# A change to a kernel

A Trainium2 kernel in raw Bass. Each change is traced through the code before it is run; then its result is given, and at the end why.

## The inputs

From the reference program:

~~~python
kernel_name = 'mk_xattn_ffn_d1_seqx_r8_05dd63'
~~~

The reference program's inputs, by name, type and shape:

~~~text
x: float32 [4, 256, 128]
ctx_1024: float32 [4, 256, 128]
mask_BxS2_bf1: bool [4, 256]
L0_xattn_g_x: float32 [128]
L0_xattn_b_x: float32 [128]
L0_xattn_g_l: float32 [128]
L0_xattn_b_l: float32 [128]
L0_xattn_Wq: float32 [128, 1024]
L0_xattn_Wkv: float32 [128, 2048]
L0_xattn_Wout: float32 [1024, 128]
L0_xattn_g_o: float32 [128]
L0_xattn_b_o: float32 [128]
L0_ffn_centroids: float32 [64, 128]
L0_ffn_expert_biases: float32 [64]
L0_ffn_Ws_up: float32 [128, 64]
L0_ffn_Ws_down: float32 [64, 128]
L0_ffn_W_up: float32 [64, 128, 64]
L0_ffn_W_down: float32 [64, 64, 128]
~~~

## The kernel

This version passes the check below. Parts that the changes do not touch are left out, as marked.

~~~python
from contextlib import ExitStack
import concourse.bass as bass
from concourse import mybir
F32 = mybir.dt.float32
F32R = mybir.dt.float32r
F16 = mybir.dt.float16
U8 = mybir.dt.uint8
ALU = mybir.AluOpType
ACT = mybir.ActivationFunctionType
AX_X = mybir.AxisListType.X
P = 128
EPS = 1e-5
COMBINE_EPS = 1e-8
TOP_K = 8
MASKED = -1e30
LEAST = -3.0e38
RANGE16 = 4096.0
def xattn_moe(nc, x, ctx_in, mask, g_x, b_x, g_l, b_l, wq, wkv, wout, g_o, b_o,
              centroids, expert_biases, ws_up, ws_down, w_up, w_down, out):
    B, S, D = x.shape
    T = B * S
    NT = T // P
    KEYS = 2 * S
    KT = KEYS // P
    QT = S // P
    DH = 64
    INNER = wq.shape[1]
    PAIRS = INNER // (2 * DH)
    SCALE = DH ** -0.5
    E, _, FF = w_up.shape
    FT = E * FF // P
    TILES = 2 * QT
    assert D == P and TILES == 4 and KEYS == 512
    stack = ExitStack()
    with stack:
        def sem(name):
            return stack.enter_context(nc.semaphore(name))
# ... lines 38 to 44 left out
                offset += (size + 31) // 32 * 32
            return made, offset
        base = (nc.sbuf_base + 31) // 32 * 32
        (ident, one16, ident16, zeros16, cols, stats, mv, rs, tmp, neg_max, p_sum, p_scaled, p_rinv,
         ), top = lay(base, [
            ("ident", [P, P], F32), ("one16", [P, P], F16), ("ident16", [P, P], F16), ("zeros16", [P, 512], F16),
            ("cols", [P, 4], F32), ("stats", [P, 2 * NT, 6], F32), ("mv", [P, 2 * NT, 2], F32),
            ("rs", [P, 2 * NT], F32), ("tmp", [P, 2, 2 * NT], F32),
            ("neg_max", [P, TILES], F32), ("p_sum", [P, TILES], F32), ("p_scaled", [P, TILES], F32), ("p_rinv", [P, TILES], F32),
        ])
        late_base = top
        (w_all, kv_hi, kv_lo, q_hi, q_lo), top = lay(top, [
            ("w_all", [P, PAIRS, 6, P], F32R),
            ("kv_hi", [P, B, KEYS], F32R), ("kv_lo", [P, B, KEYS], F32R),
            ("q_hi", [P, 2, T], F32R), ("q_lo", [P, 2, T], F32R),
        ])
        late_end = top
        (m_st, wo_st, v_st, mask_add), top = lay(top, [
            ("m_st", [P, 4, P], F32R), ("wo_st", [P, 2, P], F32R),
            ("v_st", [P, B, KT, P], F32), ("mask_add", [P, B, KEYS], F32),
        ])
        v_base = top
        (v_all,), top = lay(top, [("v_all", [P, B * KT, INNER], F32)])
        v_end = top
        step_base = top
        (tok, x_in, kvT, wqT, wkT), end1 = lay(step_base, [
            ("tok", [P, B, KT, P], F32), ("x_in", [P, NT, P], F32), ("kvT", [P, B, KEYS], F32),
            ("wqT", [P, PAIRS, P], F32), ("wkT", [P, PAIRS, 2, P], F32),
        ])
# ... lines 74 to 80 left out
        (wq_s, wkv_s, wv_hi, wv_lo, wo_s, mask_u8), end1 = lay(raw_base, [
            ("wq_s", [P, INNER], F32), ("wkv_s", [P, 2 * INNER], F32),
            ("wv_hi", [P, INNER], F32R), ("wv_lo", [P, INNER], F32R),
            ("wo_s", [P, PAIRS, P], F32), ("mask_u8", [P, B, S], U8),
        ])
# ... lines 86 to 111 left out
        ps = stack.enter_context(nc.psum_tensor("ps", [P, 8, 512], F32))
        OUT_BANK, SCORE_BANK, T_BANK, AV_BANK, Q_BANK = 0, 2, 4, 6, 7
        U_BANK, CW_BANK, Y_BANK = 2, 6, 0
        s_x, s_ctx, s_cols, s_mask = sem("s_x"), sem("s_ctx"), sem("s_cols"), sem("s_mask")
        s_wq, s_wkv, s_wo = sem("s_wq"), sem("s_wkv"), sem("s_wo")
        s_late = sem("s_late")
        s_wup, s_wdn = sem("s_wup"), sem("s_wdn")
        s_mst, s_wst = sem("s_mst"), sem("s_wst")
        s_vst = [sem(f"s_vst{b}") for b in range(B)]
        s_pool = sem("s_pool")
        s_dve = sem("s_dve")
        s_var, s_std = sem("s_var"), sem("s_std")
        s_tok = sem("s_tok")
        s_tp = sem("s_tp")
        s_wT = sem("s_wT")
        s_kvT, s_kvhi, s_kvlo = sem("s_kvT"), sem("s_kvhi"), sem("s_kvlo")
        s_m, s_mhi, s_mlo = sem("s_m"), sem("s_mhi"), sem("s_mlo")
        s_wvhi, s_wvlo = sem("s_wvhi"), sem("s_wvlo")
        s_wohi, s_wolo = sem("s_wohi"), sem("s_wolo")
        s_v, s_vact, s_vdve = sem("s_v"), sem("s_vact"), sem("s_vdve")
        s_maskadd = sem("s_maskadd")
        s_held = sem("s_held")
        s_score, s_masked, s_exp = sem("s_score"), sem("s_masked"), sem("s_exp")
        s_scaled, s_rinv = sem("s_scaled"), sem("s_rinv")
        s_phi, s_plo, s_pT, s_pTsb = sem("s_phi"), sem("s_plo"), sem("s_pT"), sem("s_pTsb")
        s_av, s_aohi, s_aolo, s_wout = sem("s_av"), sem("s_aohi"), sem("s_aolo"), sem("s_wout")
        s_q, s_qhi, s_qlo = sem("s_q"), sem("s_qhi"), sem("s_qlo")
# ... lines 139 to 153 left out
        def row(v):
            return v.rearrange("(a d) -> a d", a=1)
        def col(v):
            return v.rearrange("(d a) -> d a", a=1)
        block = stack.enter_context(nc.Block())
        @block.sync
        def _(sp):
            sp.dma_start(x_in[:, :, :], x.rearrange("b (q p) d -> p (b q) d", p=P)).then_inc(s_x, 16)
            for b in range(B):
                sp.dma_start(tok[:, b, 0:QT, :],
                             ctx_in[b, :, :].rearrange("(q p) d -> p q d", p=P)).then_inc(s_ctx, 16)
            for i, v in enumerate((g_x, b_x, g_l, b_l)):
                sp.dma_start(cols[:, i:i + 1], col(v)).then_inc(s_cols, 16)
            sp.dma_start(mask_u8[:, :, :],
                         mask.rearrange("(o b) s -> o b s", o=1).broadcast_to([P, B, S])).then_inc(s_mask, 16)
            def stage_m(pair):
                sp.dma_start(m_st[:, :, :].bitcast(F32), w_all[:, bass.ds(pair, 1), 0:4, :]
                             .rearrange("p a k c -> p (a k) c").bitcast(F32)).then_inc(s_mst, 16)
            def stage_wo(pair):
                sp.dma_start(wo_st[:, :, :].bitcast(F32), w_all[:, bass.ds(pair, 1), 4:6, :]
                             .rearrange("p a k c -> p (a k) c").bitcast(F32)).then_inc(s_wst, 16)
            def stage_v(pair, b):
                sp.dma_start(v_st[:, b, :, :], v_all[:, b * KT:(b + 1) * KT, bass.ds(pair * P, P)])\
                    .then_inc(s_vst[b], 16)
            sp.wait_ge(s_mlo, PAIRS // 2)
            stage_m(0)
            sp.wait_ge(s_wolo, 1)
            stage_wo(0)
            for b in range(B):
                sp.wait_ge(s_vact, (b + 1) * KT)
                sp.wait_ge(s_vdve, (b + 1) * KT)
                stage_v(0, b)
            with sp.Fori(0, PAIRS - 1) as pr:
                sp.wait_ge(s_q, (pr + 1) * 4)
                stage_m(pr + 1)
                for b in range(B):
                    sp.wait_ge(s_av, pr * B + (b + 2))
                    stage_v(pr + 1, b)
                sp.wait_ge(s_wout, pr * B + (B + 1))
                stage_wo(pr + 1)
            for b in range(B):
                sp.wait_ge(s_vst[b], 16 * PAIRS)
            sp.dma_start(x_res[:, :, :], x.rearrange("b (q p) d -> p (b q) d", p=P)).then_inc(s_late, 16)
            sp.dma_start(go_row[:, :], row(g_o).broadcast_to([P, P])).then_inc(s_late, 16)
            sp.dma_start(bo_row[:, :], row(b_o).broadcast_to([P, P])).then_inc(s_late, 16)
            sp.dma_start(bias_row[:, :], row(expert_biases).broadcast_to([P, E])).then_inc(s_late, 16)
            sp.dma_start(cent[:, :], centroids).then_inc(s_late, 16)
            sp.dma_start(wsu[:, :], ws_up).then_inc(s_late, 16)
            sp.dma_start(wsd[:, :], ws_down).then_inc(s_late, 16)
            for half in range(2):
                sp.wait_ge(s_y, half + 1)
                sp.dma_start(out.rearrange("b (q p) d -> p (b q) d", p=P)[:, 4 * half:4 * half + 4, :],
                             y_out[:, 4 * half:4 * half + 4, :]).then_inc(s_out, 16)
            sp.wait_ge(s_out, 32)
        LATE = 16 * 7
# ... lines 209 to 278 left out
            split_down(FT - 1, 1, 2 * FT - 1)
        @block.scalar
        def _(act):
            act.dma_start(wkv_s[:, :], wkv).then_inc(s_wkv, 16)
            act.dma_start(wq_s[:, :], wq).then_inc(s_wq, 16)
            act.dma_start(wo_s[:, :, :], wout.rearrange("(r p) d -> p r d", p=P)).then_inc(s_wo, 16)
            for n in range(2):
                act.wait_ge(s_var, n + 1)
                width = (2 * NT, NT)[n]
                act.activation(rs[:, 0:width], tmp[:, 0, 0:width], ACT.Sqrt).then_inc(s_std, 1)
            act.wait_ge(s_wkv, 16)
            act.activation(wv_hi[:, :], wkv_s[:, INNER:2 * INNER], ACT.Copy).then_inc(s_wvhi, 1)
            act.wait_ge(s_wo, 16)
            act.activation(w_all[:, :, 4, :], wo_s[:, :, :], ACT.Copy).then_inc(s_wohi, 1)
            for g in range(PAIRS // 2):
                act.wait_ge(s_m, g + 1)
                act.activation(w_all[:, 2 * g:2 * g + 2, 0:2, :],
                               ps[:, SCORE_BANK + g, :].rearrange("p (r k c) -> p r k c", r=2, k=2),
                               ACT.Copy).then_inc(s_mhi, 1)
            act.wait_ge(s_cols, 64)
            for b in range(B):
                act.wait_ge(s_tp, 5 + b)
                for part in range(2):
                    act.activation(kvT[:, b, part * S:(part + 1) * S],
                                   ps[:, AV_BANK + b % 2, part * S:(part + 1) * S], ACT.Identity,
                                   bias=cols[:, 2 * part + 1:2 * part + 2],
                                   scale=cols[:, 2 * part:2 * part + 1]).then_inc(s_kvT, 1)
            def exp(k, t, guard=True):
                act.wait_ge(s_masked, k + 1)
                if guard:
                    act.wait_ge(s_plo, k - (TILES - 1))
                act.activation(prob[:, t, :], sc[:, t % 2, :], ACT.Exp, bias=neg_max[:, t:t + 1],
                               scale=-1.0, accum_out=p_sum[:, t:t + 1]).then_inc(s_exp, 1)
            def evac_t(k, step, t):
                act.wait_ge(s_pT, k + 1)
# ... lines 314 to 316 left out
                act.activation(probT[:, head, :, qt * P:(qt + 1) * P],
                               ps[:, T_BANK + t % 2, :].rearrange("p (k c) -> p k c", k=KT),
                               ACT.Copy).then_inc(s_pTsb, 1)
            def ao_high(step):
                act.wait_ge(s_av, step + 2)
                act.wait_ge(s_wout, step + 1)
                act.activation(ao_hi[:, :], ps[:, AV_BANK, 0:S], ACT.Copy).then_inc(s_aohi, 1)
            def q_high(c, quarter):
                act.wait_ge(s_q, c + 1)
                head, half = quarter % 2, quarter // 2
                act.activation(q_hi[:, head, half * 512:(half + 1) * 512], ps[:, Q_BANK, :],
                               ACT.Copy).then_inc(s_qhi, 1)
            for c in range(4):
                q_high(c, c)
            for t in range(TILES):
                exp(t, t, guard=False)
            for n in range(0, 2 * B * KT, 2):
                act.wait_ge(s_v, n + 1)
                act.activation(v_all[:, n // 2, 0:512], ps[:, T_BANK + n % 4, :], ACT.Copy)\
                    .then_inc(s_vact, 1)
            def pair_body(pr, last):
                for b in range(B):
                    step = pr * B + b
                    k = pr * (B * TILES) + b * TILES
                    more = not (last and b == B - 1)
                    evac_t(k, step, 0)
                    for t in range(1, TILES):
                        evac_t(k + t, step, t)
                        if more:
                            exp(k + (TILES + t - 1), t - 1)
                    if more:
                        exp(k + (2 * TILES - 1), TILES - 1)
                    if not last:
                        q_high(pr * 4 + (4 + b), b)
                    ao_high(step)
# ... lines 352 to 413 left out
        def _(pe):
            def three(o, a_hi, a_lo, b_hi, b_lo, start=True, stop=True):
                skip = not (start and stop)
                pe.matmul(o, a_hi, b_hi, start=start, stop=False, skip_group_check=skip)
                pe.matmul(o, a_hi, b_lo, start=False, stop=False, skip_group_check=skip)
                return pe.matmul(o, a_lo, b_hi, start=False, stop=stop, skip_group_check=skip)
            pe.wait_ge(s_pool, 8)
            for g, (w, loaded) in enumerate(((wkv_s, s_wkv), (wkv_s, s_wkv), (wq_s, s_wq), (wq_s, s_wq))):
                pe.wait_ge(loaded, 16)
                for j in range(4):
                    r = 4 * (g % 2) + j
                    mm = pe.transpose(ps[:, SCORE_BANK + g, j * P:(j + 1) * P], w[:, r * P:(r + 1) * P],
                                      ident[:, :])
                mm.then_inc(s_tp, 1)
            pe.wait_ge(s_wT, 6)
            for g in range(PAIRS // 2):
                for j in range(2):
                    r = 2 * g + j
                    mm = pe.matmul(ps[:, SCORE_BANK + g, j * 256:(j + 1) * 256], wqT[:, r, :],
                                   wkT[:, r, :, :], start=True, stop=True)
                mm.then_inc(s_m, 1)
            for b in range(B):
                pe.wait_ge(s_tok, b + 1)
                if b >= 2:
                    pe.wait_ge(s_kvT, 2 * (b - 1))
                for j in range(KT):
                    mm = pe.transpose(ps[:, AV_BANK + b % 2, j * P:(j + 1) * P], tok[:, b, j, :],
                                      ident[:, :])
                mm.then_inc(s_tp, 1)
            for n in range(2):
                mm = pe.matmul(ps[:, OUT_BANK + n, :], zeros16[:, 0:P], zeros16[:, :], start=True, stop=True)
            mm.then_inc(s_wout, 1)
            def queries(c, quarter):
                head, half = quarter % 2, quarter // 2
                rows = slice(2 * half, 2 * half + 2)
                three(ps[:, Q_BANK, :].rearrange("p (b s) -> p b s", b=2),
                      m_st[:, head, :], m_st[:, 2 + head, :],
                      kv_hi[:, rows, S:2 * S], kv_lo[:, rows, S:2 * S]).then_inc(s_q, 1)
            def scores(b, t):
                head, qt = t // QT, t % QT
                at = b * S + qt * P
                three(ps[:, SCORE_BANK + t % 2, :], q_hi[:, head, at:at + P], q_lo[:, head, at:at + P],
                      kv_hi[:, b, :], kv_lo[:, b, :]).then_inc(s_score, 1)
            pe.wait_ge(s_kvlo, B)
            pe.wait_ge(s_mst, 16)
            for c in range(4):
                if c:
                    pe.wait_ge(s_qlo, c)
                queries(c, c)
            pe.wait_ge(s_qlo, 4)
            pe.wait_ge(s_mlo, PAIRS // 2)
            for t in range(TILES):
                if t >= 2:
                    pe.wait_ge(s_masked, t - 1)
                scores(0, t)
            pe.wait_ge(s_wvlo, 1)
            for n in range(2 * B * KT):
                if n >= 4:
                    pe.wait_ge(s_vdve if n % 2 else s_vact, n // 2 - 1)
                b, j, half = n // (2 * KT), n // 2 % KT, n % 2
                cut = slice(half * 512, (half + 1) * 512)
                three(ps[:, T_BANK + n % 4, :], kv_hi[:, b, j * P:(j + 1) * P], kv_lo[:, b, j * P:(j + 1) * P],
                      wv_hi[:, cut], wv_lo[:, cut]).then_inc(s_v, 1)
            pe.wait_ge(s_vact, B * KT)
            pe.wait_ge(s_vdve, B * KT)
            pe.sem_inc(s_av, 1)
            def transpose_p(k, t):
                pe.wait_ge(s_plo, k + 1)
                pe.wait_ge(s_pTsb, k + 1)
# ... lines 483 to 503 left out
            def pair_body(pr, first, last):
                for b in range(B):
                    step = pr * B + b
                    k = pr * (B * TILES) + b * TILES
                    more = not (last and b == B - 1)
                    for t in range(TILES):
                        transpose_p(k + t, t)
                        if t == 1 and not (first and b == 0):
                            if b == 1:
                                pe.wait_ge(s_wst, pr * 16 + 16)
                            project(step - 1, (b - 1) % B)
                        if more:
                            pe.wait_ge(s_masked, k + (TILES + t - 1))
                            if t == 0 and b == B - 1:
                                pe.wait_ge(s_qlo, pr * 4 + 6)
                            if t == 0 and b == 1:
                                pe.wait_ge(s_qlo, pr * 4 + 4)
                            scores((b + 1) % B, t)
                    if not last:
                        pe.wait_ge(s_mst, pr * 16 + 32)
                        pe.wait_ge(s_qlo, pr * 4 + (4 + b))
                        queries(pr * 4 + (4 + b), b)
                    attend(pr, step, b)
# ... lines 527 to 617 left out
        def _(dve):
            count = [0]
            def chain(ins):
                ins.then_inc(s_dve, 1)
                count[0] += 1
            def chained():
                dve.wait_ge(s_dve, count[0])
            chain(dve.memset(mask_add[:, :, S:KEYS], 0.0))
            dve.wait_ge(s_mask, 16)
            dve.tensor_scalar(mask_add[:, :, 0:S], mask_u8[:, :, :], -MASKED, MASKED, ALU.mult, ALU.add)\
               .then_inc(s_maskadd, 1)
            def inverse_std(w, done):
                dve.wait_ge(*done)
                chain(dve.reciprocal(rs[:, 0:w], rs[:, 0:w]))
                chained()
                chain(dve.tensor_tensor(tmp[:, 1, 0:w], rs[:, 0:w], rs[:, 0:w], ALU.mult))
                chained()
                chain(dve.tensor_tensor(tmp[:, 1, 0:w], tmp[:, 1, 0:w], tmp[:, 0, 0:w], ALU.mult))
                chained()
                chain(dve.tensor_scalar(tmp[:, 1, 0:w], tmp[:, 1, 0:w], -0.5, 1.5, ALU.mult, ALU.add))
                chained()
                chain(dve.tensor_tensor(rs[:, 0:w], rs[:, 0:w], tmp[:, 1, 0:w], ALU.mult))
                chained()
            def moments(tiles):
                for j, tile in enumerate(tiles):
                    chain(dve.bn_stats(stats[:, j, :], tile))
                chained()
                for j in range(len(tiles)):
                    chain(dve.bn_aggr(mv[:, j, :], stats[:, j, :]))
                chained()
            def normalise(o, tile, j):
                return dve.tensor_scalar(o, tile, mv[:, j, 0:1], rs[:, j:j + 1], ALU.subtract, ALU.mult)
            latents = [tok[:, b, QT + q, :] for b in range(B) for q in range(QT)]
            contexts = [tok[:, b, q, :] for b in range(B) for q in range(QT)]
            raw = [x_in[:, j, :] for j in range(NT)]
            dve.wait_ge(s_x, 16)
            dve.wait_ge(s_ctx, 16 * B)
            moments(raw + contexts)
            dve.tensor_scalar(tmp[:, 0, :], mv[:, :, 1], EPS, None, ALU.add).then_inc(s_var, 1)
            dve.wait_ge(s_pool, 5)
            for g in range(2):
                dve.wait_ge(s_tp, g + 1)
                for head in range(2):
                    cut = slice(head * DH, (head + 1) * DH)
                    dve.tensor_copy(wkT[cut, 4 * g:4 * g + 4, head, :],
                                    ps[cut, SCORE_BANK + g, :].rearrange("p (r c) -> p r c", r=4))\
                       .then_inc(s_wT, 1)
            for g in range(2):
                dve.wait_ge(s_tp, g + 3)
                dve.tensor_copy(wqT[:, 4 * g:4 * g + 4, :],
                                ps[:, SCORE_BANK + 2 + g, :].rearrange("p (r c) -> p r c", r=4))\
                   .then_inc(s_wT, 1)
            inverse_std(2 * NT, (s_std, 1))
            for j in range(NT):
                chain(normalise(latents[j], raw[j], j))
            for j in range(NT):
                chain(normalise(contexts[j], contexts[j], NT + j))
            chained()
            moments(latents)
            dve.tensor_scalar(tmp[:, 0, 0:NT], mv[:, 0:NT, 1], EPS, None, ALU.add).then_inc(s_var, 1)
            inverse_std(NT, (s_std, 2))
            for b in range(B):
                chain(normalise(latents[2 * b], latents[2 * b], 2 * b))
                normalise(latents[2 * b + 1], latents[2 * b + 1], 2 * b + 1).then_inc(s_tok, 1)
            for g in range(PAIRS // 2):
                dve.wait_ge(s_mhi, g + 1)
                dve.tensor_tensor(w_all[:, 2 * g:2 * g + 2, 2:4, :],
                                  ps[:, SCORE_BANK + g, :].rearrange("p (r k c) -> p r k c", r=2, k=2),
                                  w_all[:, 2 * g:2 * g + 2, 0:2, :].bitcast(F32), ALU.subtract)\
                   .then_inc(s_mlo, 1)
            for b in range(B):
                dve.wait_ge(s_kvT, 2 * (b + 1))
                dve.tensor_copy(kv_hi[:, b, :], kvT[:, b, :]).then_inc(s_kvhi, 1)
                dve.wait_ge(s_kvhi, b + 1)
                dve.tensor_tensor(kv_lo[:, b, :], kvT[:, b, :], kv_hi[:, b, :].bitcast(F32), ALU.subtract)\
                   .then_inc(s_kvlo, 1)
            def mask_scores(k, t, guard=True):
                dve.wait_ge(s_score, k + 1)
                if guard:
                    dve.wait_ge(s_exp, k - 1)
                dve.sem_inc(s_held, 1)
                return dve.tensor_tensor_reduce(sc[:, t % 2, :], ps[:, SCORE_BANK + t % 2, :],
                                                mask_now, -SCALE, -LEAST, ALU.add, ALU.min,
                                                neg_max[:, t:t + 1]).then_inc(s_masked, 1)
            def invert(kk, t):
                dve.wait_ge(s_exp, kk * 2 + 2)
                dve.tensor_scalar(p_scaled[:, t:t + 2], p_sum[:, t:t + 2], 1.0 / RANGE16, None, ALU.mult)\
                   .then_inc(s_scaled, 1)
                dve.wait_ge(s_scaled, kk + 1)
                dve.reciprocal(p_rinv[:, t:t + 2], p_scaled[:, t:t + 2]).then_inc(s_rinv, 1)
            def split_low(k, t):
                dve.wait_ge(s_phi, k + 1)
                dve.scalar_tensor_tensor(out=p_lo[:, t, :], in0=prob[:, t, :], scalar=p_rinv[:, t:t + 1],
                                         in1=p_hi[:, t, :], op0=ALU.mult, op1=ALU.subtract)\
                   .then_inc(s_plo, 1)
            def ao_low(step):
                dve.wait_ge(s_aohi, step + 1)
                dve.tensor_tensor(ao_lo[:, :], ps[:, AV_BANK, 0:S], ao_hi[:, :].bitcast(F32),
                                  ALU.subtract).then_inc(s_aolo, 1)
            def q_low(c, quarter):
                dve.wait_ge(s_qhi, c + 1)
                head, half = quarter % 2, quarter // 2
                cut = slice(half * 512, (half + 1) * 512)
                dve.tensor_tensor(q_lo[:, head, cut], ps[:, Q_BANK, :], q_hi[:, head, cut].bitcast(F32),
                                  ALU.subtract).then_inc(s_qlo, 1)
            for c in range(4):
                q_low(c, c)
            dve.wait_ge(s_maskadd, 1)
            chained()
            mask_now = mask_add[:, 0, :]
            for t in range(TILES):
                mask_scores(t, t, guard=t >= 2)
                if t % 2:
                    invert(t // 2, t - 1)
            dve.wait_ge(s_wvhi, 1)
            dve.tensor_tensor(wv_lo[:, :], wkv_s[:, INNER:2 * INNER], wv_hi[:, :].bitcast(F32),
                              ALU.subtract).then_inc(s_wvlo, 1)
            dve.wait_ge(s_wohi, 1)
            dve.tensor_tensor(w_all[:, :, 5, :], wo_s[:, :, :], w_all[:, :, 4, :].bitcast(F32),
                              ALU.subtract).then_inc(s_wolo, 1)
            for t in range(2):
                split_low(t, t)
            for n in range(1, 2 * B * KT, 2):
                dve.wait_ge(s_v, n + 1)
                dve.tensor_copy(v_all[:, n // 2, 512:1024], ps[:, T_BANK + n % 4, :]).then_inc(s_vdve, 1)
            def pair_body(pr, last):
                nonlocal mask_now
                for b in range(B):
                    step = pr * B + b
                    k = pr * (B * TILES) + (b + 1) * TILES
                    kk = pr * (B * 2) + (b + 1) * 2
                    more = not (last and b == B - 1)
                    mask_now = mask_add[:, (b + 1) % B, :]
                    for t in range(2):
                        if more:
                            mask_scores(k + t, t)
                        split_low(k - (2 - t), t + 2)
                    if more:
                        mask_scores(k + 2, 2)
                        invert(kk, 0)
                        mask_scores(k + 3, 3)
                        split_low(k, 0)
                        invert(kk + 1, 2)
                        split_low(k + 1, 1)
                    if not last:
                        q_low(pr * 4 + (4 + b), b)
                    ao_low(step)
            dve.sem_inc(s_aolo, 1)
            with dve.Fori(0, PAIRS - 1) as pr:
                pair_body(pr, False)
            pair_body(PAIRS - 1, True)
            dve.wait_ge(s_wout, PAIRS * B + 1)
            dve.tensor_copy(outT[:, 0:512], ps[:, OUT_BANK, :]).then_inc(s_outT, 1)
            dve.wait_ge(s_late, LATE)
            dve.tensor_copy(wsu_hi[:, :], wsu[:, :]).then_inc(s_sw, 1)
# ... lines 773 to 868 left out
INPUTS = ["x", "ctx_1024", "mask_BxS2_bf1", "L0_xattn_g_x", "L0_xattn_b_x", "L0_xattn_g_l", "L0_xattn_b_l",
# ... lines 870 to 872 left out
def kernel(**inputs):
# ... lines 874 to 878 left out
    for name in INPUTS:
# ... lines 880 to 883 left out
        args.append(nc.dram_tensor("in_" + name, a.shape, mybir.dt.from_np(a.dtype), kind="ExternalInput").ap())
    shape = inputs["x"].shape
    args.append(nc.dram_tensor("out_0", shape, F32, kind="ExternalOutput").ap())
# ... lines 887 to 890 left out
~~~

## The check

Each version is built for the chip and then run in the instruction-level simulator with its race detector on. The run must end, and the outputs must be finite and agree with the reference within bounds. A version can fail by a data race, a semaphore race, a deadlock, NaN or inf, wrong values, a read of memory that it has not written, or a refusal by the build. The simulator fills memory that was never written with NaN and refuses most reads of bytes that still belong to an earlier tile.

## Change 1, to the kernel above

~~~diff
--- before.py
+++ after.py
@@ -45,11 +45,11 @@
                 offset += (size + 31) // 32 * 32
             return made, offset
         base = (nc.sbuf_base + 31) // 32 * 32
-        (ident, one16, ident16, zeros16, cols, stats, mv, rs, tmp, neg_max, p_sum, p_scaled, p_rinv,
+        (ident, one16, ident16, zeros16, cols, stats, mv, rs, shift, tmp, neg_max, p_sum, p_scaled, p_rinv,
          ), top = lay(base, [
             ("ident", [P, P], F32), ("one16", [P, P], F16), ("ident16", [P, P], F16), ("zeros16", [P, 512], F16),
             ("cols", [P, 4], F32), ("stats", [P, 2 * NT, 6], F32), ("mv", [P, 2 * NT, 2], F32),
-            ("rs", [P, 2 * NT], F32), ("tmp", [P, 2, 2 * NT], F32),
+            ("rs", [P, 2 * NT], F32), ("shift", [P, 2 * NT], F32), ("tmp", [P, 2, 2 * NT], F32),
             ("neg_max", [P, TILES], F32), ("p_sum", [P, TILES], F32), ("p_scaled", [P, TILES], F32), ("p_rinv", [P, TILES], F32),
         ])
         late_base = top
@@ -112,8 +112,15 @@
         ps = stack.enter_context(nc.psum_tensor("ps", [P, 8, 512], F32))
         OUT_BANK, SCORE_BANK, T_BANK, AV_BANK, Q_BANK = 0, 2, 4, 6, 7
         U_BANK, CW_BANK, Y_BANK = 2, 6, 0
+        V_BANKS = (0, 1, 6, 7)
+        CHUNKS = 2 * B * KT
+        between = {7: ["q0"], 8: ["q1"], 9: ["q2"], 10: ["q3"], 13: ["s0"], 14: ["s1", "x0"], 16: ["x1"],
+                   17: ["s2", "i0"], 18: ["s3", "x2"], 20: ["x3"], 21: ["lo0"], 22: ["i2"], 23: ["lo1"],
+                   26: ["lo2"]}
+        OPENING = [item for n in range(CHUNKS) for item in [f"v{n}"] + between.get(n, [])]
+        OPENING = [(item.rstrip("0123456789"), int(item.lstrip("vqsxilo"))) for item in OPENING]
         s_x, s_ctx, s_cols, s_mask = sem("s_x"), sem("s_ctx"), sem("s_cols"), sem("s_mask")
-        s_wq, s_wkv, s_wo = sem("s_wq"), sem("s_wkv"), sem("s_wo")
+        s_wq, s_wk, s_wv, s_wo = sem("s_wq"), sem("s_wk"), sem("s_wv"), sem("s_wo")
         s_late = sem("s_late")
         s_wup, s_wdn = sem("s_wup"), sem("s_wdn")
         s_mst, s_wst = sem("s_mst"), sem("s_wst")
@@ -121,8 +128,9 @@
         s_pool = sem("s_pool")
         s_dve = sem("s_dve")
         s_var, s_std = sem("s_var"), sem("s_std")
-        s_tok = sem("s_tok")
-        s_tp = sem("s_tp")
+        s_tok, s_tokc = sem("s_tok"), sem("s_tokc")
+        s_shift = sem("s_shift")
+        s_tp, s_kvtp = sem("s_tp"), sem("s_kvtp")
         s_wT = sem("s_wT")
         s_kvT, s_kvhi, s_kvlo = sem("s_kvT"), sem("s_kvhi"), sem("s_kvlo")
         s_m, s_mhi, s_mlo = sem("s_m"), sem("s_mhi"), sem("s_mlo")
@@ -158,10 +166,15 @@
         block = stack.enter_context(nc.Block())
         @block.sync
         def _(sp):
-            sp.dma_start(x_in[:, :, :], x.rearrange("b (q p) d -> p (b q) d", p=P)).then_inc(s_x, 16)
-            for b in range(B):
-                sp.dma_start(tok[:, b, 0:QT, :],
-                             ctx_in[b, :, :].rearrange("(q p) d -> p q d", p=P)).then_inc(s_ctx, 16)
+            def load_tokens(half):
+                for b in (2 * half, 2 * half + 1):
+                    sp.dma_start(x_in[:, QT * b:QT * (b + 1), :],
+                                 x[b, :, :].rearrange("(q p) d -> p q d", p=P)).then_inc(s_x, 16)
+                for b in (2 * half, 2 * half + 1):
+                    sp.dma_start(tok[:, b, 0:QT, :],
+                                 ctx_in[b, :, :].rearrange("(q p) d -> p q d", p=P)).then_inc(s_ctx, 16)
+            load_tokens(0)
+            load_tokens(1)
             for i, v in enumerate((g_x, b_x, g_l, b_l)):
                 sp.dma_start(cols[:, i:i + 1], col(v)).then_inc(s_cols, 16)
             sp.dma_start(mask_u8[:, :, :],
@@ -175,7 +188,7 @@
             def stage_v(pair, b):
                 sp.dma_start(v_st[:, b, :, :], v_all[:, b * KT:(b + 1) * KT, bass.ds(pair * P, P)])\
                     .then_inc(s_vst[b], 16)
-            sp.wait_ge(s_mlo, PAIRS // 2)
+            sp.wait_ge(s_mlo, 1)
             stage_m(0)
             sp.wait_ge(s_wolo, 1)
             stage_wo(0)
@@ -279,30 +292,70 @@
             split_down(FT - 1, 1, 2 * FT - 1)
         @block.scalar
         def _(act):
-            act.dma_start(wkv_s[:, :], wkv).then_inc(s_wkv, 16)
+            act.dma_start(wkv_s[:, 0:INNER], wkv[:, 0:INNER]).then_inc(s_wk, 16)
             act.dma_start(wq_s[:, :], wq).then_inc(s_wq, 16)
+            act.dma_start(wkv_s[:, INNER:2 * INNER], wkv[:, INNER:2 * INNER]).then_inc(s_wv, 16)
             act.dma_start(wo_s[:, :, :], wout.rearrange("(r p) d -> p r d", p=P)).then_inc(s_wo, 16)
-            for n in range(2):
-                act.wait_ge(s_var, n + 1)
-                width = (2 * NT, NT)[n]
-                act.activation(rs[:, 0:width], tmp[:, 0, 0:width], ACT.Sqrt).then_inc(s_std, 1)
-            act.wait_ge(s_wkv, 16)
-            act.activation(wv_hi[:, :], wkv_s[:, INNER:2 * INNER], ACT.Copy).then_inc(s_wvhi, 1)
-            act.wait_ge(s_wo, 16)
-            act.activation(w_all[:, :, 4, :], wo_s[:, :, :], ACT.Copy).then_inc(s_wohi, 1)
-            for g in range(PAIRS // 2):
+            def root(half):
+                act.wait_ge(s_var, half + 1)
+                act.activation(rs[:, half * NT:(half + 1) * NT], tmp[:, 0, half * NT:(half + 1) * NT], ACT.Sqrt)\
+                    .then_inc(s_std, 1)
+            def evac_wk(g):
+                act.wait_ge(s_tp, g + 1)
+                for head in range(2):
+                    cut = slice(head * DH, (head + 1) * DH)
+                    act.activation(wkT[cut, 4 * g:4 * g + 4, head, :],
+                                   ps[cut, SCORE_BANK + g, :].rearrange("p (r c) -> p r c", r=4),
+                                   ACT.Copy).then_inc(s_wT, 1)
+            def evac_wq(g):
+                act.wait_ge(s_tp, g + 3)
+                act.activation(wqT[:, 4 * g:4 * g + 4, :],
+                               ps[:, SCORE_BANK + 2 + g, :].rearrange("p (r c) -> p r c", r=4),
+                               ACT.Copy).then_inc(s_wT, 1)
+            def normalise_context(b):
+                if b % 2 == 0:
+                    act.wait_ge(s_shift, b // 2 + 1)
+                for q in range(QT):
+                    j = b // 2 * NT + 4 + b % 2 * QT + q
+                    ins = act.activation(tok[:, b, q, :], tok[:, b, q, :], ACT.Identity,
+                                         bias=shift[:, j:j + 1], scale=rs[:, j:j + 1])
+                    ins.then_inc(s_tokc, 1)
+            def m_high(g):
                 act.wait_ge(s_m, g + 1)
                 act.activation(w_all[:, 2 * g:2 * g + 2, 0:2, :],
                                ps[:, SCORE_BANK + g, :].rearrange("p (r k c) -> p r k c", r=2, k=2),
                                ACT.Copy).then_inc(s_mhi, 1)
-            act.wait_ge(s_cols, 64)
-            for b in range(B):
-                act.wait_ge(s_tp, 5 + b)
+            def evac_tokens(b):
+                act.wait_ge(s_kvtp, b + 1)
                 for part in range(2):
                     act.activation(kvT[:, b, part * S:(part + 1) * S],
                                    ps[:, AV_BANK + b % 2, part * S:(part + 1) * S], ACT.Identity,
                                    bias=cols[:, 2 * part + 1:2 * part + 2],
                                    scale=cols[:, 2 * part:2 * part + 1]).then_inc(s_kvT, 1)
+            root(0)
+            act.wait_ge(s_pool, 5)
+            evac_wk(0)
+            root(1)
+            evac_wk(1)
+            normalise_context(0)
+            normalise_context(1)
+            evac_wq(0)
+            evac_wq(1)
+            normalise_context(2)
+            normalise_context(3)
+            act.wait_ge(s_cols, 64)
+            evac_tokens(0)
+            evac_tokens(1)
+            act.wait_ge(s_wv, 16)
+            act.activation(wv_hi[:, :], wkv_s[:, INNER:2 * INNER], ACT.Copy).then_inc(s_wvhi, 1)
+            m_high(0)
+            m_high(1)
+            m_high(2)
+            m_high(3)
+            evac_tokens(2)
+            evac_tokens(3)
+            act.wait_ge(s_wo, 16)
+            act.activation(w_all[:, :, 4, :], wo_s[:, :, :], ACT.Copy).then_inc(s_wohi, 1)
             def exp(k, t, guard=True):
                 act.wait_ge(s_masked, k + 1)
                 if guard:
@@ -321,19 +374,20 @@
                 act.wait_ge(s_av, step + 2)
                 act.wait_ge(s_wout, step + 1)
                 act.activation(ao_hi[:, :], ps[:, AV_BANK, 0:S], ACT.Copy).then_inc(s_aohi, 1)
-            def q_high(c, quarter):
+            def q_high(c, quarter, bank=Q_BANK):
                 act.wait_ge(s_q, c + 1)
                 head, half = quarter % 2, quarter // 2
-                act.activation(q_hi[:, head, half * 512:(half + 1) * 512], ps[:, Q_BANK, :],
+                act.activation(q_hi[:, head, half * 512:(half + 1) * 512], ps[:, bank, :],
                                ACT.Copy).then_inc(s_qhi, 1)
-            for c in range(4):
-                q_high(c, c)
-            for t in range(TILES):
-                exp(t, t, guard=False)
-            for n in range(0, 2 * B * KT, 2):
-                act.wait_ge(s_v, n + 1)
-                act.activation(v_all[:, n // 2, 0:512], ps[:, T_BANK + n % 4, :], ACT.Copy)\
-                    .then_inc(s_vact, 1)
+            for what, n in OPENING:
+                if what == "v" and n % 2 == 0:
+                    act.wait_ge(s_v, n + 1)
+                    act.activation(v_all[:, n // 2, 0:512], ps[:, V_BANKS[n % 4], :], ACT.Copy)\
+                        .then_inc(s_vact, 1)
+                elif what == "q":
+                    q_high(n, n, T_BANK + n % 2)
+                elif what == "x":
+                    exp(n, n, guard=False)
             def pair_body(pr, last):
                 for b in range(B):
                     step = pr * B + b
@@ -418,13 +472,24 @@
                 pe.matmul(o, a_hi, b_lo, start=False, stop=False, skip_group_check=skip)
                 return pe.matmul(o, a_lo, b_hi, start=False, stop=stop, skip_group_check=skip)
             pe.wait_ge(s_pool, 8)
-            for g, (w, loaded) in enumerate(((wkv_s, s_wkv), (wkv_s, s_wkv), (wq_s, s_wq), (wq_s, s_wq))):
+            for g, (w, loaded) in enumerate(((wkv_s, s_wk), (wkv_s, s_wk), (wq_s, s_wq), (wq_s, s_wq))):
                 pe.wait_ge(loaded, 16)
                 for j in range(4):
                     r = 4 * (g % 2) + j
                     mm = pe.transpose(ps[:, SCORE_BANK + g, j * P:(j + 1) * P], w[:, r * P:(r + 1) * P],
                                       ident[:, :])
                 mm.then_inc(s_tp, 1)
+            def transpose_tokens(b):
+                pe.wait_ge(s_tok, b + 1)
+                pe.wait_ge(s_tokc, QT * (b + 1))
+                if b >= 2:
+                    pe.wait_ge(s_kvT, 2 * (b - 1))
+                for j in range(KT):
+                    mm = pe.transpose(ps[:, AV_BANK + b % 2, j * P:(j + 1) * P], tok[:, b, j, :],
+                                      ident[:, :])
+                mm.then_inc(s_kvtp, 1)
+            transpose_tokens(0)
+            transpose_tokens(1)
             pe.wait_ge(s_wT, 6)
             for g in range(PAIRS // 2):
                 for j in range(2):
@@ -432,21 +497,12 @@
                     mm = pe.matmul(ps[:, SCORE_BANK + g, j * 256:(j + 1) * 256], wqT[:, r, :],
                                    wkT[:, r, :, :], start=True, stop=True)
                 mm.then_inc(s_m, 1)
-            for b in range(B):
-                pe.wait_ge(s_tok, b + 1)
-                if b >= 2:
-                    pe.wait_ge(s_kvT, 2 * (b - 1))
-                for j in range(KT):
-                    mm = pe.transpose(ps[:, AV_BANK + b % 2, j * P:(j + 1) * P], tok[:, b, j, :],
-                                      ident[:, :])
-                mm.then_inc(s_tp, 1)
-            for n in range(2):
-                mm = pe.matmul(ps[:, OUT_BANK + n, :], zeros16[:, 0:P], zeros16[:, :], start=True, stop=True)
-            mm.then_inc(s_wout, 1)
-            def queries(c, quarter):
+            transpose_tokens(2)
+            transpose_tokens(3)
+            def queries(c, quarter, bank=Q_BANK):
                 head, half = quarter % 2, quarter // 2
                 rows = slice(2 * half, 2 * half + 2)
-                three(ps[:, Q_BANK, :].rearrange("p (b s) -> p b s", b=2),
+                three(ps[:, bank, :].rearrange("p (b s) -> p b s", b=2),
                       m_st[:, head, :], m_st[:, 2 + head, :],
                       kv_hi[:, rows, S:2 * S], kv_lo[:, rows, S:2 * S]).then_inc(s_q, 1)
             def scores(b, t):
@@ -454,28 +510,38 @@
                 at = b * S + qt * P
                 three(ps[:, SCORE_BANK + t % 2, :], q_hi[:, head, at:at + P], q_lo[:, head, at:at + P],
                       kv_hi[:, b, :], kv_lo[:, b, :]).then_inc(s_score, 1)
-            pe.wait_ge(s_kvlo, B)
-            pe.wait_ge(s_mst, 16)
-            for c in range(4):
-                if c:
-                    pe.wait_ge(s_qlo, c)
-                queries(c, c)
-            pe.wait_ge(s_qlo, 4)
-            pe.wait_ge(s_mlo, PAIRS // 2)
-            for t in range(TILES):
-                if t >= 2:
-                    pe.wait_ge(s_masked, t - 1)
-                scores(0, t)
             pe.wait_ge(s_wvlo, 1)
-            for n in range(2 * B * KT):
-                if n >= 4:
-                    pe.wait_ge(s_vdve if n % 2 else s_vact, n // 2 - 1)
-                b, j, half = n // (2 * KT), n // 2 % KT, n % 2
-                cut = slice(half * 512, (half + 1) * 512)
-                three(ps[:, T_BANK + n % 4, :], kv_hi[:, b, j * P:(j + 1) * P], kv_lo[:, b, j * P:(j + 1) * P],
-                      wv_hi[:, cut], wv_lo[:, cut]).then_inc(s_v, 1)
+            for what, n in OPENING:
+                if what == "v":
+                    b, j, half = n // (2 * KT), n // 2 % KT, n % 2
+                    if n % (2 * KT) == 0:
+                        pe.wait_ge(s_kvlo, b + 1)
+                    if n == 2:
+                        pe.wait_ge(s_kvT, 2 * B)
+                    if n >= 4:
+                        pe.wait_ge(s_vdve if n % 2 else s_vact, n // 2 - 1)
+                    cut = slice(half * 512, (half + 1) * 512)
+                    three(ps[:, V_BANKS[n % 4], :], kv_hi[:, b, j * P:(j + 1) * P],
+                          kv_lo[:, b, j * P:(j + 1) * P], wv_hi[:, cut], wv_lo[:, cut]).then_inc(s_v, 1)
+                elif what == "q":
+                    if n == 0:
+                        pe.wait_ge(s_kvlo, B)
+                        pe.wait_ge(s_mst, 16)
+                        pe.wait_ge(s_mlo, PAIRS // 2)
+                    if n >= 2:
+                        pe.wait_ge(s_qlo, n - 1)
+                    queries(n, n, T_BANK + n % 2)
+                elif what == "s":
+                    if n == 0:
+                        pe.wait_ge(s_qlo, 4)
+                    if n >= 2:
+                        pe.wait_ge(s_masked, n - 1)
+                    scores(0, n)
             pe.wait_ge(s_vact, B * KT)
             pe.wait_ge(s_vdve, B * KT)
+            for n in range(2):
+                mm = pe.matmul(ps[:, OUT_BANK + n, :], zeros16[:, 0:P], zeros16[:, :], start=True, stop=True)
+            mm.then_inc(s_wout, 1)
             pe.sem_inc(s_av, 1)
             def transpose_p(k, t):
                 pe.wait_ge(s_plo, k + 1)
@@ -623,74 +689,80 @@
             def chained():
                 dve.wait_ge(s_dve, count[0])
             chain(dve.memset(mask_add[:, :, S:KEYS], 0.0))
-            dve.wait_ge(s_mask, 16)
-            dve.tensor_scalar(mask_add[:, :, 0:S], mask_u8[:, :, :], -MASKED, MASKED, ALU.mult, ALU.add)\
-               .then_inc(s_maskadd, 1)
-            def inverse_std(w, done):
+            def inverse_std(w, done, at=0):
+                r, v, t = rs[:, at:at + w], tmp[:, 0, at:at + w], tmp[:, 1, at:at + w]
                 dve.wait_ge(*done)
-                chain(dve.reciprocal(rs[:, 0:w], rs[:, 0:w]))
+                chain(dve.reciprocal(r, r))
                 chained()
-                chain(dve.tensor_tensor(tmp[:, 1, 0:w], rs[:, 0:w], rs[:, 0:w], ALU.mult))
+                chain(dve.tensor_tensor(t, r, r, ALU.mult))
                 chained()
-                chain(dve.tensor_tensor(tmp[:, 1, 0:w], tmp[:, 1, 0:w], tmp[:, 0, 0:w], ALU.mult))
+                chain(dve.tensor_tensor(t, t, v, ALU.mult))
                 chained()
-                chain(dve.tensor_scalar(tmp[:, 1, 0:w], tmp[:, 1, 0:w], -0.5, 1.5, ALU.mult, ALU.add))
+                chain(dve.tensor_scalar(t, t, -0.5, 1.5, ALU.mult, ALU.add))
                 chained()
-                chain(dve.tensor_tensor(rs[:, 0:w], rs[:, 0:w], tmp[:, 1, 0:w], ALU.mult))
+                chain(dve.tensor_tensor(r, r, t, ALU.mult))
                 chained()
-            def moments(tiles):
-                for j, tile in enumerate(tiles):
+            def moments(tiles, at=0):
+                for j, tile in enumerate(tiles, at):
                     chain(dve.bn_stats(stats[:, j, :], tile))
                 chained()
-                for j in range(len(tiles)):
+                for j in range(at, at + len(tiles)):
                     chain(dve.bn_aggr(mv[:, j, :], stats[:, j, :]))
                 chained()
             def normalise(o, tile, j):
                 return dve.tensor_scalar(o, tile, mv[:, j, 0:1], rs[:, j:j + 1], ALU.subtract, ALU.mult)
-            latents = [tok[:, b, QT + q, :] for b in range(B) for q in range(QT)]
-            contexts = [tok[:, b, q, :] for b in range(B) for q in range(QT)]
-            raw = [x_in[:, j, :] for j in range(NT)]
-            dve.wait_ge(s_x, 16)
-            dve.wait_ge(s_ctx, 16 * B)
-            moments(raw + contexts)
-            dve.tensor_scalar(tmp[:, 0, :], mv[:, :, 1], EPS, None, ALU.add).then_inc(s_var, 1)
-            dve.wait_ge(s_pool, 5)
-            for g in range(2):
-                dve.wait_ge(s_tp, g + 1)
-                for head in range(2):
-                    cut = slice(head * DH, (head + 1) * DH)
-                    dve.tensor_copy(wkT[cut, 4 * g:4 * g + 4, head, :],
-                                    ps[cut, SCORE_BANK + g, :].rearrange("p (r c) -> p r c", r=4))\
-                       .then_inc(s_wT, 1)
-            for g in range(2):
-                dve.wait_ge(s_tp, g + 3)
-                dve.tensor_copy(wqT[:, 4 * g:4 * g + 4, :],
-                                ps[:, SCORE_BANK + 2 + g, :].rearrange("p (r c) -> p r c", r=4))\
-                   .then_inc(s_wT, 1)
-            inverse_std(2 * NT, (s_std, 1))
-            for j in range(NT):
-                chain(normalise(latents[j], raw[j], j))
-            for j in range(NT):
-                chain(normalise(contexts[j], contexts[j], NT + j))
-            chained()
-            moments(latents)
-            dve.tensor_scalar(tmp[:, 0, 0:NT], mv[:, 0:NT, 1], EPS, None, ALU.add).then_inc(s_var, 1)
-            inverse_std(NT, (s_std, 2))
-            for b in range(B):
-                chain(normalise(latents[2 * b], latents[2 * b], 2 * b))
-                normalise(latents[2 * b + 1], latents[2 * b + 1], 2 * b + 1).then_inc(s_tok, 1)
-            for g in range(PAIRS // 2):
+            def spread_of(half):
+                at = half * NT
+                dve.wait_ge(s_x, 32 * (half + 1))
+                dve.wait_ge(s_ctx, 32 * (half + 1))
+                moments([x_in[:, 4 * half + j, :] for j in range(4)]
+                        + [tok[:, 2 * half + b, q, :] for b in range(2) for q in range(QT)], at)
+                chain(dve.tensor_scalar(tmp[:, 0, at:at + 4], mv[:, at:at + 4, 1], 1.0 + EPS, EPS * EPS,
+                                        ALU.mult, ALU.add))
+                chained()
+                dve.tensor_scalar(tmp[:, 0, at + 4:at + NT], mv[:, at + 4:at + NT, 1], EPS, None, ALU.add)\
+                   .then_inc(s_var, 1)
+            def normalise_half(half):
+                at = half * NT
+                inverse_std(NT, (s_std, half + 1), at)
+                dve.scalar_tensor_tensor(out=shift[:, at + 4:at + NT], in0=mv[:, at + 4:at + NT, 0], scalar=-1.0,
+                                         in1=rs[:, at + 4:at + NT], op0=ALU.mult, op1=ALU.mult)\
+                   .then_inc(s_shift, 1)
+                for b in (2 * half, 2 * half + 1):
+                    for q in range(QT):
+                        j = at + b % 2 * QT + q
+                        ins = normalise(tok[:, b, QT + q, :], x_in[:, QT * b + q, :], j)
+                        if q == 0:
+                            chain(ins)
+                    ins.then_inc(s_tok, 1)
+            def split_tokens(b):
+                dve.wait_ge(s_kvT, 2 * (b + 1))
+                dve.tensor_copy(kv_hi[:, b, :], kvT[:, b, :]).then_inc(s_kvhi, 1)
+                dve.wait_ge(s_kvhi, b + 1)
+                dve.tensor_tensor(kv_lo[:, b, :], kvT[:, b, :], kv_hi[:, b, :].bitcast(F32), ALU.subtract)\
+                   .then_inc(s_kvlo, 1)
+            def m_low(g):
                 dve.wait_ge(s_mhi, g + 1)
                 dve.tensor_tensor(w_all[:, 2 * g:2 * g + 2, 2:4, :],
                                   ps[:, SCORE_BANK + g, :].rearrange("p (r k c) -> p r k c", r=2, k=2),
                                   w_all[:, 2 * g:2 * g + 2, 0:2, :].bitcast(F32), ALU.subtract)\
                    .then_inc(s_mlo, 1)
-            for b in range(B):
-                dve.wait_ge(s_kvT, 2 * (b + 1))
-                dve.tensor_copy(kv_hi[:, b, :], kvT[:, b, :]).then_inc(s_kvhi, 1)
-                dve.wait_ge(s_kvhi, b + 1)
-                dve.tensor_tensor(kv_lo[:, b, :], kvT[:, b, :], kv_hi[:, b, :].bitcast(F32), ALU.subtract)\
-                   .then_inc(s_kvlo, 1)
+            spread_of(0)
+            spread_of(1)
+            normalise_half(0)
+            normalise_half(1)
+            dve.wait_ge(s_mask, 16)
+            dve.tensor_scalar(mask_add[:, :, 0:S], mask_u8[:, :, :], -MASKED, MASKED, ALU.mult, ALU.add)\
+               .then_inc(s_maskadd, 1)
+            split_tokens(0)
+            split_tokens(1)
+            dve.wait_ge(s_wvhi, 1)
+            dve.tensor_tensor(wv_lo[:, :], wkv_s[:, INNER:2 * INNER], wv_hi[:, :].bitcast(F32),
+                              ALU.subtract).then_inc(s_wvlo, 1)
+            for g in range(PAIRS // 2):
+                m_low(g)
+            split_tokens(2)
+            split_tokens(3)
             def mask_scores(k, t, guard=True):
                 dve.wait_ge(s_score, k + 1)
                 if guard:
@@ -714,32 +786,30 @@
                 dve.wait_ge(s_aohi, step + 1)
                 dve.tensor_tensor(ao_lo[:, :], ps[:, AV_BANK, 0:S], ao_hi[:, :].bitcast(F32),
                                   ALU.subtract).then_inc(s_aolo, 1)
-            def q_low(c, quarter):
+            def q_low(c, quarter, bank=Q_BANK):
                 dve.wait_ge(s_qhi, c + 1)
                 head, half = quarter % 2, quarter // 2
                 cut = slice(half * 512, (half + 1) * 512)
-                dve.tensor_tensor(q_lo[:, head, cut], ps[:, Q_BANK, :], q_hi[:, head, cut].bitcast(F32),
+                dve.tensor_tensor(q_lo[:, head, cut], ps[:, bank, :], q_hi[:, head, cut].bitcast(F32),
                                   ALU.subtract).then_inc(s_qlo, 1)
-            for c in range(4):
-                q_low(c, c)
             dve.wait_ge(s_maskadd, 1)
             chained()
             mask_now = mask_add[:, 0, :]
-            for t in range(TILES):
-                mask_scores(t, t, guard=t >= 2)
-                if t % 2:
-                    invert(t // 2, t - 1)
-            dve.wait_ge(s_wvhi, 1)
-            dve.tensor_tensor(wv_lo[:, :], wkv_s[:, INNER:2 * INNER], wv_hi[:, :].bitcast(F32),
-                              ALU.subtract).then_inc(s_wvlo, 1)
+            for what, n in OPENING:
+                if what == "v" and n % 2:
+                    dve.wait_ge(s_v, n + 1)
+                    dve.tensor_copy(v_all[:, n // 2, 512:1024], ps[:, V_BANKS[n % 4], :]).then_inc(s_vdve, 1)
+                elif what == "q":
+                    q_low(n, n, T_BANK + n % 2)
+                elif what == "s":
+                    mask_scores(n, n, guard=n >= 2)
+                elif what == "i":
+                    invert(n // 2, n)
+                elif what == "lo":
+                    split_low(n, n)
             dve.wait_ge(s_wohi, 1)
             dve.tensor_tensor(w_all[:, :, 5, :], wo_s[:, :, :], w_all[:, :, 4, :].bitcast(F32),
                               ALU.subtract).then_inc(s_wolo, 1)
-            for t in range(2):
-                split_low(t, t)
-            for n in range(1, 2 * B * KT, 2):
-                dve.wait_ge(s_v, n + 1)
-                dve.tensor_copy(v_all[:, n // 2, 512:1024], ps[:, T_BANK + n % 4, :]).then_inc(s_vdve, 1)
             def pair_body(pr, last):
                 nonlocal mask_now
                 for b in range(B):
@@ -748,11 +818,11 @@
                     kk = pr * (B * 2) + (b + 1) * 2
                     more = not (last and b == B - 1)
                     mask_now = mask_add[:, (b + 1) % B, :]
-                    for t in range(2):
-                        if more:
-                            mask_scores(k + t, t)
-                        split_low(k - (2 - t), t + 2)
                     if more:
+                        mask_scores(k, 0)
+                    split_low(k - 1, 3)
+                    if more:
+                        mask_scores(k + 1, 1)
                         mask_scores(k + 2, 2)
                         invert(kk, 0)
                         mask_scores(k + 3, 3)
@@ -762,6 +832,8 @@
                     if not last:
                         q_low(pr * 4 + (4 + b), b)
                     ao_low(step)
+                    if more:
+                        split_low(k + 2, 2)
             dve.sem_inc(s_aolo, 1)
             with dve.Fori(0, PAIRS - 1) as pr:
                 pair_body(pr, False)
~~~

### Trace

1. The diff in order:
- `shift` [P,16] F32 added after `rs` (64 bytes a partition).
- `V_BANKS` (0,1,6,7), `CHUNKS` and `OPENING`; semaphores `s_wk`, `s_wv`, `s_tokc`, `s_shift`, `s_kvtp`.
- sync: x and ctx loads split by batch on `s_x` and `s_ctx`; `stage_m(0)` waits `s_mlo` 1.
- scalar: split `wkv` load, half-width roots, `wkT`/`wqT` evacuation, context normalisation, reordered prologue, interleaved opening.
- tensor: tokens on `s_kvtp`, V on banks 0,1,6,7, opening queries on 4,5, zero matmuls later.
- vector: moments per half, one combined inverse std for latents, reordered splits, opening list, `split_low` moved in `pair_body`.

2. Constants and parsing. B=4, S=256, QT=2, NT=8, KT=4, PAIRS=8, CHUNKS=32. `"lo2"` gives `rstrip` "lo" and `lstrip` "2"; "x0", "i2" and "v31" parse likewise. All three engines walk one list, so q, s and v items meet in a common order.

3. Do the token loads reach their readers? `load_tokens(0)` issues x b0, x b1, ctx b0, ctx b1; `load_tokens(1)` issues x b2, x b3, ctx b2, ctx b3. Nothing is waited between them on `sp`. Each x load does `.then_inc(s_x, 16)`, so `s_x` climbs to 64, and `s_ctx` likewise.

4. The reader `spread_of(0)` does `dve.wait_ge(s_x, 32)` and `dve.wait_ge(s_ctx, 32)`, then `bn_stats` on `x_in[:, 0..3, :]` and `tok[:, 0..1, 0..1, :]`. Could 32 arrive without b0 and b1 complete? Four DMAs are in flight on `s_x`. "DMA: Bandwidth & Descriptors" in the Trainium skill says completion is not FIFO per issuing engine, and that two DMAs in flight sharing a semaphore let a later one's engine increments fill an earlier one's count. For example, b0 at 16, b1 at 12 and b2 at 4 make 32 while four engines of b1 still owe bytes. The wait at 32 can be met by different sets of increments. Nothing in `sp` holds b2 back until 32 has been observed.

5. Does another wait cover it? `spread_of(1)` waits 64 on both, but only after the reads of `spread_of(0)`. The earlier code waited for everything: `s_x` 16 of 16, `s_ctx` 64 of 64, `s_cols` 64 of 64. `s_vst` has a semaphore per b, and the new `s_wk`/`s_wv` are separate. Thus the partial thresholds on `s_x` and `s_ctx` are new and uncovered.

6. Statistics arithmetic. Normalising twice gives (x-m)/sqrt(v+eps) divided by sqrt(v/(v+eps)+eps), that is (x-m)/sqrt(v(1+eps)+eps²). The code uses `1.0 + EPS` and `EPS * EPS`, which agrees. Indices: half 1, b=3, q=1 gives latent j=8+2+1=11, matching `x_in` 7 at stats slot 8+3; context j=8+4+2+1=15 matches slot 15. `shift` is -mean*rs, and ACT computes rs*x+shift. `shift` is written by DVE under `s_shift` after the chained `rs`, before ACT reads either.

7. Prologue waits. ACT: root(0) `s_var` 1, evac_wk(0), root(1) `s_var` 2. DVE runs both spreads before waiting `s_std` 1, so no cycle. PE then needs `s_tok` 1 and `s_tokc` 2, supplied after `s_shift` 1; `s_wT` reaches 6 after evac_wq(1), which depends only on `s_tp` 4 and earlier items. ACT's evac_tokens(0) needs `s_kvtp` 1, already issuable. PE's transpose_tokens(2) into bank 6 waits `s_kvT` 2, and (3) into bank 7 waits 4. DVE split_tokens(0..1) needs `s_kvT` 4, then `s_wvhi`; all are produced in order. The `wkT` zeroing is held off by `s_pool` 5 on ACT now.

8. PSUM in the opening. v0 and v1 use banks 0 and 1, unused before. v2 waits `s_kvT` 8, so banks 6 and 7 are drained of tokens. v4 waits `s_vact` 1, v5 `s_vdve` 1, v31 `s_vdve` 14, each naming the previous occupant's reader. q0 into bank 4 waits `s_mlo` 4, releasing banks 2 to 5; q2 waits `s_qlo` 1. s0 in bank 2 waits `s_qlo` 4; s2 waits `s_masked` 1. The zero matmuls to banks 0 and 1 follow `s_vact` 16 and `s_vdve` 16. These close.

9. `stage_m(0)` after `s_mlo` 1 copies pair 0, which g=0 covers as pairs 0 and 1. DVE's increment follows `s_mhi` 1, so high and low parts are both present.

10. `split_low` move. The opening does 0,1,2; step 0 has k=4 and does 3, then 4, 5, and 6 after `ao_low`. The final step does only k-1=127 because `more` is false. Slot 2 is overwritten after `ao_low(step)`, which follows `s_aohi`, itself after that step's `s_av`. The bodies of `attend` and `transpose_p` are partly left out, so their exact increments are not judged. In the opening, `invert(0)` needs `s_exp` 2; ACT does x1 after v16 and PE needs nothing from DVE after s2 to produce v16. No cycle appears.

11. `wo_s` is now read by DVE after the V copies and three `split_low` calls. Whether its bytes alias a later buffer depends on `raw_base`, in left-out lines; no finding rests on it. `shift` grows the layout by 64 bytes, and the total cannot be formed.

12. Weighing: arithmetic, bank reuse and cross-engine order close. Two waits do not: `s_x` ≥ 32 and `s_ctx` ≥ 32 with 64 in flight. They come first in DVE's work and exist on every schedule as ambiguous thresholds. The associated stale read of `x_in` or `tok` is the same fault's data side and depends on timing. The forecast is a semaphore race report on `s_x` at `spread_of(0)`.

Verdict before the run: it fails with a semaphore race (chance of passing: 14 in 100).

### Result

The version failed with a semaphore race.

~~~text
SemaphoreRace: DVE (I-2326) waits for semaphore $100 s_x >= 32, which can be met by SP (I-133) (incremented it to 16), SP (I-134) (incremented it to 32) and also by SP (I-137) (incremented it to 48), SP (I-138) (incremented it to 64): on hardware the wait may pass after either.
~~~

## Trying a fix

Steps 4 and 5 found this fault. The message's `s_x >= 32` is `spread_of(0)`; I-133 and I-134 are the loads of x b0 and b1, I-137 and I-138 those of b2 and b3. `s_ctx` repeats the slip. Each half needs its own semaphore pair, waited in full.

~~~diff
--- before.py
+++ after.py
@@ -120,5 +120,6 @@
         OPENING = [item for n in range(CHUNKS) for item in [f"v{n}"] + between.get(n, [])]
         OPENING = [(item.rstrip("0123456789"), int(item.lstrip("vqsxilo"))) for item in OPENING]
-        s_x, s_ctx, s_cols, s_mask = sem("s_x"), sem("s_ctx"), sem("s_cols"), sem("s_mask")
+        s_x, s_ctx = [sem(f"s_x{h}") for h in range(2)], [sem(f"s_ctx{h}") for h in range(2)]
+        s_cols, s_mask = sem("s_cols"), sem("s_mask")
         s_wq, s_wk, s_wv, s_wo = sem("s_wq"), sem("s_wk"), sem("s_wv"), sem("s_wo")
         s_late = sem("s_late")
@@ -170,8 +171,8 @@
                 for b in (2 * half, 2 * half + 1):
                     sp.dma_start(x_in[:, QT * b:QT * (b + 1), :],
-                                 x[b, :, :].rearrange("(q p) d -> p q d", p=P)).then_inc(s_x, 16)
+                                 x[b, :, :].rearrange("(q p) d -> p q d", p=P)).then_inc(s_x[half], 16)
                 for b in (2 * half, 2 * half + 1):
                     sp.dma_start(tok[:, b, 0:QT, :],
-                                 ctx_in[b, :, :].rearrange("(q p) d -> p q d", p=P)).then_inc(s_ctx, 16)
+                                 ctx_in[b, :, :].rearrange("(q p) d -> p q d", p=P)).then_inc(s_ctx[half], 16)
             load_tokens(0)
             load_tokens(1)
@@ -714,6 +715,6 @@
             def spread_of(half):
                 at = half * NT
-                dve.wait_ge(s_x, 32 * (half + 1))
-                dve.wait_ge(s_ctx, 32 * (half + 1))
+                dve.wait_ge(s_x[half], 32)
+                dve.wait_ge(s_ctx[half], 32)
                 moments([x_in[:, 4 * half + j, :] for j in range(4)]
                         + [tok[:, 2 * half + b, q, :] for b in range(2) for q in range(QT)], at)
~~~

Each of the four semaphores now receives exactly two increments of 16, and its only printed wait asks for all 32, so no increment can stand in for another. Both halves still load without a wait between them. Two more semaphores are taken. The risks are a use of `s_x` or `s_ctx` in a left-out line, and a second fault in the reordered opening or in aliased buffers that the first report hid. The printed waits close, so passing is likely. Chance of passing: 82 in 100.

The patched version passed the check.

The run confirms that a semaphore pair per half passes; the patched version was not run on a chip. The patch cures the fault: each wait asks for the full 32 that its two loads give. It adds no wait and keeps both halves in flight, at the price of two more semaphores. The `s_x` and `s_ctx` edits ran together, so the run does not prove the need for the `s_ctx` edits alone.

## Why change 1 failed

The deciding rule is in "DMA: Bandwidth & Descriptors" of the Trainium skill: when DMAs in flight share one semaphore, only the full total of their increments shows that all of them have landed. Before the change a single x load fed `s_x`, and `16 * B` was the full total on `s_ctx`.

A chip could be harmed too. The page reports stale partitions observed on trn2 from this pattern, and here `bn_stats` could read `x_in` before batch 1 has fully arrived.

The trace in hindsight. The forecast before the run was right, and steps 4 and 5 decided it.

Step 1 is false in "x and ctx loads split by batch": the ctx loads already stood in `for b in range(B)`, and only the x load was newly split.

The `s_ctx` wait that step 12 names beside `s_x` has the same fault. The message does not report it, and the patched version mends it too.

Steps 10 and 11 left doubts on `attend`, `transpose_p` and the aliasing of `wo_s`. The patched version changes only the token semaphores, so the check found no fault there; that is no result from a chip.

To carry over. When one bulk load is split so that compute can start on the first part, compare each wait with every increment that can be in flight on its semaphore. A threshold below that total does not show that the first DMAs landed, even when one queue issued them in order, unless the later DMAs are held back until the first ones' full count has been observed.
